# Reordering the post-attention (second norm and FFN) work across four engine streams (Pool, PE, ACT and DVE) of the pipelined adaLN block, with new slot positions for the fill work

A Trainium2 kernel in raw Bass, reviewed for correctness before it was run.

## The reference

~~~python
import numpy as np
import jax
import jax.numpy as jnp
def _softmax(x, axis=-1):
    return jax.nn.softmax(x, axis=axis)
def _gelu(x):
    return jax.nn.gelu(x, approximate=True)
def _silu(x):
    return jax.nn.silu(x)
def _sigmoid(x):
    return jax.nn.sigmoid(x)
def _layernorm(x, axis=-1, eps=1e-05):
    m = jnp.mean(x, axis=axis, keepdims=True)
    v = jnp.var(x, axis=axis, keepdims=True)
    return (x - m) / jnp.sqrt(v + eps)
def _scatter_add(tgt, idx, src, axis=0):
    return tgt.at[idx].add(src)
def _segment_sum(src, seg, n):
    return jax.ops.segment_sum(src, seg, n)
kernel_name = 'mk_adaln_d1_jaxref_r4_8d4f0b'
def setup_inputs(seed: int=0):
    np.random.seed(seed)
    _w = jnp.asarray
    def _L0_attn_setup():
        import jax, jax.numpy as jnp
        import numpy as np
        import math
        B, L, D, H = (2, 512, 256, 16)
        def _log_sparse_mask(L):
            m = np.zeros((L, L), dtype=bool)
            for i in range(L):
                for k in range(int(math.log2(i + 1)) + 1):
                    j = i - 2 ** k
                    if j >= 0:
                        m[i, j] = True
                m[i, i] = True
            return m
        key = jax.random.key(seed)
        ks = jax.random.split(key, 9)
        s = 0.02
        return {'x': jax.random.normal(ks[0], (B, L, D), dtype=jnp.float32), 'Wq': jax.random.normal(ks[1], (D, D), dtype=jnp.float32) * s, 'bq': jnp.zeros((D,), dtype=jnp.float32), 'Wk': jax.random.normal(ks[2], (D, D), dtype=jnp.float32) * s, 'bk': jnp.zeros((D,), dtype=jnp.float32), 'Wv': jax.random.normal(ks[3], (D, D), dtype=jnp.float32) * s, 'bv': jnp.zeros((D,), dtype=jnp.float32), 'Wo': jax.random.normal(ks[4], (D, D), dtype=jnp.float32) * s, 'bo': jnp.zeros((D,), dtype=jnp.float32)}
    _L0_attn_in = _L0_attn_setup()
    def _L0_ffn_setup():
        import jax, jax.numpy as jnp
        import numpy as np
        BLOCK_SIZE = 32
        FP6_E2M3_MAX = 7.5
        def _build_fp6_e2m3_grid():
            vals = set()
            for bits in range(64):
                s = bits >> 5 & 1
                e = bits >> 3 & 3
                m = bits & 7
                v = m / 8.0 if e == 0 else (1.0 + m / 8.0) * 2.0 ** (e - 1)
                vals.add(-v if s else v)
            return np.array(sorted(vals), dtype=np.float32)
        _GRID = jnp.asarray(_build_fp6_e2m3_grid())
        def _nearest_on_grid(x, grid):
            idx = jnp.clip(jnp.searchsorted(grid, x), 0, grid.shape[0] - 1)
            idx_lo = jnp.maximum(idx - 1, 0)
            v_hi = grid[idx]
            v_lo = grid[idx_lo]
            return jnp.where(jnp.abs(x - v_lo) <= jnp.abs(x - v_hi), v_lo, v_hi)
        def _mx_quantize(t, eps=1e-30):
            rows, K = t.shape
            blocks = t.reshape(rows, K // BLOCK_SIZE, BLOCK_SIZE)
            scales = jnp.maximum(jnp.max(jnp.abs(blocks), axis=-1) / FP6_E2M3_MAX, eps)
            q = _nearest_on_grid(blocks / scales[..., None], _GRID)
            return (q, scales)
        key = jax.random.key(seed)
        k1, k2, k3 = jax.random.split(key, 3)
        x = jax.random.normal(k1, (8, 2048, 256), dtype=jnp.float32)
        weight = jax.random.normal(k2, (256, 256), dtype=jnp.float32) * 0.02
        bias = jax.random.normal(k3, (256,), dtype=jnp.float32) * 0.02
        return {'x': x, 'weight': weight, 'bias': bias}
    _L0_ffn_in = _L0_ffn_setup()
    _L0_c = _w((lambda *s: np.random.randn(*s).astype(np.float32) * 0.05)(8, 256))
    _L0_wmod = _w((lambda *s: np.random.randn(*s).astype(np.float32) * 0.05)(256, 6 * 256) * 256 ** (-0.5))
    _d = {'L0_attn_x': _L0_attn_in['x'], 'L0_attn_Wq': _L0_attn_in['Wq'], 'L0_attn_bq': _L0_attn_in['bq'], 'L0_attn_Wk': _L0_attn_in['Wk'], 'L0_attn_bk': _L0_attn_in['bk'], 'L0_attn_Wv': _L0_attn_in['Wv'], 'L0_attn_bv': _L0_attn_in['bv'], 'L0_attn_Wo': _L0_attn_in['Wo'], 'L0_attn_bo': _L0_attn_in['bo'], 'L0_ffn_weight': _L0_ffn_in['weight'], 'L0_ffn_bias': _L0_ffn_in['bias'], 'L0_c': _L0_c, 'L0_wmod': _L0_wmod}
    _x0 = _d['L0_attn_x']
    _d['L0_attn_x'] = jax.random.normal(jax.random.fold_in(jax.random.key(seed), 1), (8, 512, 256), dtype=_x0.dtype)
    del _x0
    return _d
def reference(L0_attn_x, L0_attn_Wq, L0_attn_bq, L0_attn_Wk, L0_attn_bk, L0_attn_Wv, L0_attn_bv, L0_attn_Wo, L0_attn_bo, L0_ffn_weight, L0_ffn_bias, L0_c, L0_wmod):
    def _L0_attn_ref(x, Wq, bq, Wk, bk, Wv, bv, Wo, bo):
        import jax, jax.numpy as jnp
        import numpy as np
        import math
        B, L, D, H = (2, 512, 256, 16)
        def _log_sparse_mask(L):
            m = np.zeros((L, L), dtype=bool)
            for i in range(L):
                for k in range(int(math.log2(i + 1)) + 1):
                    j = i - 2 ** k
                    if j >= 0:
                        m[i, j] = True
                m[i, i] = True
            return m
        Bx, Lx, Dx = x.shape
        dh = Dx // H
        scale = math.sqrt(dh)
        mask = jnp.asarray(_log_sparse_mask(Lx))
        q = (x @ Wq.T + bq).reshape(Bx, Lx, H, dh)
        k = (x @ Wk.T + bk).reshape(Bx, Lx, H, dh)
        v = (x @ Wv.T + bv).reshape(Bx, Lx, H, dh)
        raw = jnp.einsum('blhd,bmhd->bhlm', q, k)
        scores = jnp.where(mask, raw, 0.0) / scale
        attn = jax.nn.softmax(scores, axis=-1)
        out = jnp.einsum('bhlm,bmhd->blhd', attn, v).reshape(Bx, Lx, Dx)
        return out @ Wo.T + bo
    def _L0_ffn_ref(x, weight, bias):
        import jax, jax.numpy as jnp
        import numpy as np
        BLOCK_SIZE = 32
        FP6_E2M3_MAX = 7.5
        def _build_fp6_e2m3_grid():
            vals = set()
            for bits in range(64):
                s = bits >> 5 & 1
                e = bits >> 3 & 3
                m = bits & 7
                v = m / 8.0 if e == 0 else (1.0 + m / 8.0) * 2.0 ** (e - 1)
                vals.add(-v if s else v)
            return np.array(sorted(vals), dtype=np.float32)
        _GRID = jnp.asarray(_build_fp6_e2m3_grid())
        def _nearest_on_grid(x, grid):
            idx = jnp.clip(jnp.searchsorted(grid, x), 0, grid.shape[0] - 1)
            idx_lo = jnp.maximum(idx - 1, 0)
            v_hi = grid[idx]
            v_lo = grid[idx_lo]
            return jnp.where(jnp.abs(x - v_lo) <= jnp.abs(x - v_hi), v_lo, v_hi)
        def _mx_quantize(t, eps=1e-30):
            rows, K = t.shape
            blocks = t.reshape(rows, K // BLOCK_SIZE, BLOCK_SIZE)
            scales = jnp.maximum(jnp.max(jnp.abs(blocks), axis=-1) / FP6_E2M3_MAX, eps)
            q = _nearest_on_grid(blocks / scales[..., None], _GRID)
            return (q, scales)
        batch_shape = x.shape[:-1]
        in_features = x.shape[-1]
        x2 = x.astype(jnp.float32).reshape(-1, in_features)
        w2 = weight.astype(jnp.float32)
        xq, xs = _mx_quantize(x2)
        wq, ws = _mx_quantize(w2)
        xd = (xq * xs[..., None]).reshape(x2.shape)
        wd = (wq * ws[..., None]).reshape(w2.shape)
        out = xd @ wd.T + bias
        return out.reshape(*batch_shape, -1)
    x = L0_attn_x
    mod = (_silu(L0_c) @ L0_wmod).reshape(L0_c.shape[0], 6, 1, -1)
    sa, ca, ga, sb, cb, gb = (mod[:, 0], mod[:, 1], mod[:, 2], mod[:, 3], mod[:, 4], mod[:, 5])
    ga = (2 * (ga >= 0) - 1) * jnp.maximum(jnp.abs(ga), 0.25)
    gb = (2 * (gb >= 0) - 1) * jnp.maximum(jnp.abs(gb), 0.25)
    h = _layernorm(x, axis=-1) * (1 + ca) + sa
    x = x + ga * _L0_attn_ref(h, L0_attn_Wq, L0_attn_bq, L0_attn_Wk, L0_attn_bk, L0_attn_Wv, L0_attn_bv, L0_attn_Wo, L0_attn_bo)
    h = _layernorm(x, axis=-1) * (1 + cb) + sb
    x = x + gb * _L0_ffn_ref(h, L0_ffn_weight, L0_ffn_bias)
    return x
_drawn_inputs = setup_inputs
def setup_inputs(seed=0):
    import zlib
    import numpy as np
    out = dict(_drawn_inputs(seed))
    spreads = {'L0_attn_bq': (0.0, 0.8),
     'L0_attn_bk': (0.0, 0.8),
     'L0_attn_bv': (0.0, 0.8),
     'L0_attn_bo': (0.0, 0.33)}
    factors = {'L0_attn_Wq': 8.0,
     'L0_attn_Wk': 8.0,
     'L0_attn_Wv': 8.0,
     'L0_attn_Wo': 7.093,
     'L0_ffn_bias': 8.0}
    for name, (base, spread) in spreads.items():
        noise = np.random.default_rng([zlib.crc32(name.encode()), seed]).standard_normal(out[name].shape)
        drawn = base * np.exp(spread * noise) if base else spread * noise
        out[name] = jnp.asarray(drawn.astype(out[name].dtype))
    for name, factor in factors.items():
        out[name] = (out[name] * factor).astype(out[name].dtype)
    return out
~~~

## The kernel before

This version passed the check below.

Parts that the change does not touch are left out, as marked.

~~~python
from contextlib import ExitStack
import concourse.bass as bass
from concourse import mybir
ALU = mybir.AluOpType
ACT = mybir.ActivationFunctionType
F32 = mybir.dt.float32
F32R = mybir.dt.float32r
F8 = mybir.dt.float8e4
I32 = mybir.dt.int32
AX_X = mybir.AxisListType.X
P = 128
HEADS = 16
LN_EPS = 1e-5
BLOCK = 32
FP6_MAX = 7.5
MX_EPS = 1e-30
TO_E4M3 = 64.0
TIE_DOWN = -(2.0 ** -21) / TO_E4M3
def adaln_block(nc, x, wq, bq, wk, bk, wv, bv, wo, bo, wf, bf, cond, wmod, out):
    B, L, D = x.shape
    NT = L // P
    NC = D // P
    DH = D // HEADS
    HC = HEADS // NC
    INV_SCALE = 1.0 / float(DH) ** 0.5
    NB = D // BLOCK
    MODS = wmod.shape[1] // D
    assert P % DH == 0 and L == 512 and D == 256
    OFFS = [0]
    while 2 * max(OFFS[-1], 1) < L or OFFS[-1] == 0:
        OFFS.append(max(1, 2 * OFFS[-1]))
    NO = len(OFFS)
    assert NO == 10
    SLOT = [2 * (n % 4) + n // 4 for n in range(8)] + [8, 10]
    NS = 11
    REST = NS
    SLOTS = NS + 1
    SCOL = 192
    CHUNKS = SLOTS // 4
    QK_POOL = [3, 6, 7, 9]
    QK_DVE = [n for n in range(NO) if n not in QK_POOL]
    V_EARLY = 2
    V_AT, HT_AT, XDT_AT, FFN_AT, SUM_AT = [0, 0, 1, 2], 3, 7, [9, 9, 9, 10], [5, 6, 10]
    QK_AT = {0: [2], 1: [4], 2: [5], 3: [8]}
    QUANT_AT, DEQUANT_AT = 3, 5
    PV_POOL = [0, 2, 4, 6, 8]
    PV_DVE = [n for n in range(NO) if n not in PV_POOL]
    ORDER = [0, 1, REST] + list(range(2, NO))
    SETS = [[0, 1, 2, 3], [4, 5, 6, 7], [8, 9]]
    GABO, GA, GB, GBBF, CB, SB = range(6)
    NROWS, NATT = 6, 2
    rows_dram = nc.dram_tensor("mod_rows", [B, NROWS, D], F32, kind="Internal")
    cols_dram = nc.dram_tensor("mod_cols", [B, P, 2 * NC], F32, kind="Internal")
    with ExitStack() as ctx:
        def sb(name, shape, dt=F32):
            return ctx.enter_context(nc.sbuf_tensor(name, shape, dt))
        def sem(name):
            return ctx.enter_context(nc.semaphore(name))
        ps01, ps23, ps45, ps67 = (ctx.enter_context(nc.psum_tensor(f"ps{i}", [P, 2, 512], F32)) for i in range(4))
        ident = sb("ident", [P, P])
        sel_sum = sb("sel_sum", [P, 2, NC, 32])
        sel_bc = sb("sel_bc", [P, 4, NC, P], F32R)
        tie = sb("tie", [P, 1])
        minus_half = sb("minus_half", [P, NT])
        w_raw = sb("w_raw", [P, 5, NC, D])
        wT = sb("wT", [P, 5, NC, D])
        bias_rows = sb("bias_rows", [3 * NC, P])
        bias_cols = sb("bias_cols", [P, 3 * NC])
        wf_amax = sb("wf_amax", [P, NC * NB])
        wf_scale = sb("wf_scale", [P, NC * NB])
        wf_inv = sb("wf_inv", [P, NC * NB])
        wf_q = sb("wf_q", [P, NC * D], F8)
        cond_sb = sb("cond_sb", [B, D])
        cond_e = sb("cond_e", [B, D])
        cond_r = sb("cond_r", [B, D])
        silu = sb("silu", [B, D])
        siluT = sb("siluT", [P, NC, B])
        pv_sums = sb("pv_sums", [P, 3, NC, L])
        acc, acc_pool, pv_dve = (pv_sums[:, i] for i in range(3))
        wmod_sb = pv_sums[:, :, :, :].rearrange("p a c l -> p (a c l)").rearrange("p (k n) -> p k n", k=NC)
        pv_pool = sb("pv_pool", [P, 2, NC, L])
        mod = pv_pool[0:B, :, :, :].rearrange("p a c l -> p (a c l)")[:, 0:MODS * D].rearrange("b (m n) -> b m n", n=D)
        brow = sb("brow", [B, 2, D])
        sgn = sb("sgn", [B, 2, D])
        mag = sb("mag", [B, 2, D])
        rows8 = sb("rows8", [B, NROWS, D])
        cols8 = sb("cols8", [P, B, 2 * NC])
        rows_att = sb("rows_att", [P, NATT, D])
        rows_ffn = sb("rows_ffn", [P, NROWS - NATT, D])
        cols = sb("cols", [P, 2 * NC])
        x_in = sb("x_in", [P, NT, D])
        x_norm = sb("x_norm", [P, NT, D])
        hT = sb("hT", [P, NC, L])
        qT = sb("qT", [P, NC, L])
        kT = sb("kT", [P, NC, L])
        v_next = sb("v_next", [P, NC, L])
        sel_bc_f = v_next[:, :, :].rearrange("p c (s q) -> p c s q", q=P).rearrange("p c s q -> p (c s) q") \
            .rearrange("p (s c) q -> p s c q", c=NC)
        vT = sb("vT", [P, NC, L])
        v_sum = sb("v_sum", [P, NC])
        sum1, negmean1, sq1, var1, rstd1, shift1 = (sb(nm, [P, NT]) for nm in
                                                    ("sum1", "negmean1", "sq1", "var1", "rstd1", "shift1"))
        stats2 = sb("stats2", [P, NT, 6])
# ... lines 104 to 204 left out
        CONST_SUM = 5 + 4 * NC
        CONST_BC = CONST_SUM + 3
        CONST_ALL = CONST_BC + NO - 1
        SETUP_COLS, SETUP_ROWS = 12, 19
        NLN1, NRS1, NLN2, NRS2 = 3, 2, 3, 2
        NPOST = 3
        NSM = 5
        TILE = [(t // 2, (t % 2) * D) for t in range(NT)]
        QK_N, QP_N, PV_N = len(QK_DVE), len(QK_POOL), NO
        PP_N, PD_N = len(PV_POOL), len(PV_DVE)
# ... lines 215 to 232 left out
        def _(sp):
# ... lines 234 to 254 left out
            def col_loads(b):
                sp.wait_ge(s_hT, b)
                sp.dma_start(cols[:, :], cols_dram.ap()[b]).then_inc(s_cols, 16)
            def step(b, ahead, pre, post):
                if ahead:
                    loads(b + 3)
                if post:
                    sp.wait_ge(s_x1b, b)
                    sp.wait_ge(s_wfg, b)
# ... lines 264 to 266 left out
                if ahead:
                    col_loads(b + 3)
                if post:
                    sp.wait_ge(s_outb, b)
                    sp.dma_start(out[b - 1].rearrange("(t p) c -> p t c", p=P), outb[:, :, :]).then_inc(s_out, 16)
                if pre:
                    sp.wait_ge(s_wog, b + 1)
                    sp.wait_ge(s_xrb, b + 1)
# ... lines 275 to 290 left out
        def _(pool):
# ... lines 292 to 329 left out
                pool.wait_ge(s_rowsa, 16 * b + 16)
                pool.wait_ge(s_xres, 16 * b + 16)
                if not first(b):
                    pool.wait_ge(s_xrp, b)
                nc.gpsimd.tensor_tensor(x_res_b[:, :, :], x_res[:, :, :],
                                        rows_att[:, GABO:GABO + 1, :].broadcast_to([P, NT, D]),
                                        ALU.add).then_inc(s_xrb, 1)
            def ffn_row(i):
                return rows_ffn[:, i - NATT:i - NATT + 1, :]
            def gate_ffn(b):
                if not first(b):
                    pool.wait_ge(s_ffp, b)
                nc.gpsimd.tensor_tensor(wf_g[:, :, :], wT[:, 4, :, :],
                                        ffn_row(GB).broadcast_to([P, NC, D]), ALU.mult).then_inc(s_wfg, 1)
            def rstd_before(b):
                pool.wait_ge(s_var1, b + 1)
                nc.gpsimd.tensor_tensor(rstd1[:, :], var1[:, :], minus_half[:, :], ALU.pow).then_inc(s_rs1, 1)
                pool.wait_ge(s_rs1, NRS1 * b + 1)
                nc.gpsimd.tensor_tensor(shift1[:, :], negmean1[:, :], rstd1[:, :], ALU.mult).then_inc(s_rs1, 1)
            def rstd_after(b):
                pool.wait_ge(s_var2, b + 1)
                nc.gpsimd.tensor_tensor(rstd2[:, :], var2[:, :], minus_half[:, :], ALU.pow).then_inc(s_rs2, 1)
                pool.wait_ge(s_rs2, NRS2 * b + 1)
                nc.gpsimd.tensor_tensor(shift2[:, :], negmean2[:, :], rstd2[:, :], ALU.mult).then_inc(s_rs2, 1)
            def qk_product(b, n):
                o = OFFS[n]
                if n == QK_POOL[0]:
                    pool.wait_ge(s_qk, 2 * NC * (b + 1))
                    if not first(b):
                        pool.wait_ge(s_sp, b)
                nc.gpsimd.tensor_tensor(prod[:, n, :, o:L], qT[:, :, o:L], kT[:, :, 0:L - o],
                                        ALU.mult).then_inc(s_prodp, 1)
            def bias_x1(b):
                pool.wait_ge(s_rowsf, 16 * b + 16)
                pool.wait_ge(s_x1, b + 1)
                nc.gpsimd.tensor_tensor(x1_b[:, :, :], x1[:, :, :], ffn_row(GBBF).broadcast_to([P, NT, D]),
                                        ALU.add).then_inc(s_x1b, 1)
            def modulate(b):
                pool.wait_ge(s_x1n, b + 1)
                nc.gpsimd.tensor_tensor(x1_norm[:, :, :], x1_norm[:, :, :], ffn_row(CB).broadcast_to([P, NT, D]),
                                        ALU.mult).then_inc(s_mod, 1)
                pool.wait_ge(s_mod, b + 1)
                nc.gpsimd.tensor_tensor(h2[:, :, :], x1_norm[:, :, :], ffn_row(SB).broadcast_to([P, NT, D]),
                                        ALU.add).then_inc(s_h2, 1)
            def pv_add(b, j):
                n = PV_POOL[j + 1]
                o = OFFS[n]
                pool.wait_ge(s_pv, PV_N * b + n + 1)
                if j:
                    pool.wait_ge(s_pvpool, (PP_N - 1) * b + j)
                nc.gpsimd.tensor_tensor(acc_pool[:, :, o:L], acc_pool[:, :, o:L], pv_pool[:, j % 2, :, o:L],
                                        ALU.add).then_inc(s_pvpool, 1)
            def step(b, norm, pre, main, post):
                if norm:
                    rstd_before(b + 2)
                if main:
                    bias_x(b)
                if pre:
                    for n in QK_POOL[:-1]:
                        qk_product(b + 1, n)
                if post:
                    rstd_after(b - 1)
                    bias_x1(b - 1)
                    modulate(b - 1)
                    gate_ffn(b - 1)
                if main:
                    pv_add(b, 0)
                if pre:
                    qk_product(b + 1, QK_POOL[-1])
                if main:
                    pv_add(b, 1)
                    gate_projection(b)
                    pv_add(b, 2)
                    pv_add(b, 3)
            iterations(pool, step)
        @block.tensor
        def _(pe):
            pe.wait_ge(s_const, 3)
            pe.wait_ge(s_cset, 3)
            for k in range(NC):
                mm = nc.tensor.transpose(ps23[:, 0, B * k:B * k + B], silu[:, P * k:P * k + P], ident[0:B, 0:B])
            mm.then_inc(s_pset, 1)
            pe.wait_ge(s_aset, 2)
            pe.wait_ge(s_wmod, 16)
            for j, dst in enumerate((ps45[0:B, 0, :], ps45[0:B, 1, :], ps67[0:B, 0, :])):
                for k in range(NC):
                    mm = nc.tensor.matmul(dst, siluT[:, k, :], wmod_sb[:, k, 512 * j:512 * j + 512],
                                          start=(k == 0), stop=(k == NC - 1))
            mm.then_inc(s_pset, 1)
            pe.wait_ge(s_cset, 5)
            for j in range(2 * NC):
                mm = nc.tensor.transpose(ps23[:, 1, B * j:B * j + B], mod[:, j // NC, P * (j % NC):P * (j % NC) + P],
                                         ident[0:B, 0:B])
            pe.wait_ge(s_small, 96)
            mm = nc.tensor.transpose(ps23[:, 1, 64:64 + 3 * NC], bias_rows[:, :], ident[0:3 * NC, 0:3 * NC])
            mm.then_inc(s_pset, 1)
            pe.wait_ge(s_wld, 80)
            for i in range(5):
                if i == 4:
                    pe.wait_ge(s_cset, 11)
                if i >= 2:
                    pe.wait_ge(s_wTe, i - 1)
                ps = (ps01, ps67)[i % 2]
                if i == 1:
                    pe.wait_ge(s_cset, 4)
                for k in range(NC):
                    for c in range(NC):
                        mm = nc.tensor.transpose(ps[:, k, P * c:P * c + P], w_raw[:, i, c, P * k:P * k + P],
                                                 ident[:, :])
                mm.then_inc(s_pset, 1)
            def h_transposes(b):
                pe.wait_ge(s_xnorm, b + 1)
                if first(b):
                    pe.wait_ge(s_wTe, 5)
                else:
                    pe.wait_ge(s_vn, b)
                for t in range(NT):
                    for c in range(NC):
                        mm = nc.tensor.transpose(ps01[:, c, P * t:P * t + P], x_norm[:, t, P * c:P * c + P],
                                                 ident[:, :])
                mm.then_inc(s_hTp, 1)
            def qk(b, j):
# ... lines 452 to 473 left out
            def head_sums(b, which, norm):
                pe.wait_ge(s_prod, QK_N * b + sum(n <= max(SETS[which]) for n in QK_DVE))
                pe.wait_ge(s_prodp, QP_N * b + sum(n <= max(SETS[which]) for n in QK_POOL))
                if which == 0:
                    if first(b):
# ... lines 479 to 489 left out
                if which == 2:
                    mm.then_inc(s_sp, 1)
            def scores_by_token(b, post):
                pe.wait_ge(s_s, 2 * b + 2)
                if post:
                    pe.wait_ge(s_outb, b - 1)
                for t in range(NT):
# ... lines 497 to 500 left out
                mm.then_inc(s_T, 1)
            def weight_rows(b, post):
                pe.wait_ge(s_lo, b + 1)
                for j in range(CHUNKS):
                    if j == 2 and post:
                        pe.wait_ge(s_x1, b)
                    dst = (ps45[:, 0, :], ps45[:, 1, :], ps67[:, 0, :])[j]
# ... lines 508 to 512 left out
                    mm.then_inc(s_wrp, 1)
            def broadcast(b, k):
                s = REST if ORDER[k] == REST else SLOT[ORDER[k]]
                ps = (ps45, ps67)[k % 2]
                if k == 0 and first(b):
                    pe.wait_ge(s_selbc, 1)
                if k == 2 or k == 3:
                    pe.wait_ge(s_pv, PV_N * b + k - 1)
                if k == 4:
                    pe.wait_ge(s_acc0, b + 1)
                if k >= 5:
                    pe.wait_ge(s_pv, PV_N * b + k - 2)
                pe.wait_ge(s_wr, CHUNKS * b + max(s // 4 + 1, min(k + 2, CHUNKS)))
                for c in range(NC):
                    mm = nc.tensor.matmul(ps[:, c, :], sel_bc[:, s % 4, c, :], w_rows[:, s // 4, :],
                                          start=True, stop=True)
                mm.then_inc(s_bc, 1)
            def add_rows(ps, rows_in):
                for k2 in range(2):
                    mm = nc.tensor.matmul(ps[:, k2, :].rearrange("p (t c) -> p t c", c=D), ident[:, :],
                                          rows_in[:, 2 * k2:2 * k2 + 2, :], start=True, stop=False,
                                          skip_group_check=True)
                return mm
            def residual(b):
                pe.wait_ge(s_xrb, b + 1)
                pe.wait_ge(s_pv, PV_N * b + ORDER[NO - 1] + 1)
                add_rows(ps67, x_res_b).then_inc(s_xrp, 1)
            def project(b):
                pe.wait_ge(s_o, b + 1)
                pe.wait_ge(s_wog, b + 1)
                for t, (k2, col) in enumerate(TILE):
                    for k in range(NC):
                        mm = nc.tensor.matmul(ps67[:, k2, col:col + D], acc[:, k, P * t:P * t + P], wo_g[:, k, :],
                                              start=False, stop=(k == NC - 1), skip_group_check=True)
                mm.then_inc(s_yp, 1)
            def xd_transposes(b, pre):
                pe.wait_ge(s_xd, b + 1)
                if pre:
                    pe.wait_ge(s_qk, 2 * NC * (b + 3))
                for t in range(NT):
                    for c in range(NC):
                        mm = nc.tensor.transpose(ps23[:, c, P * t:P * t + P], xd[:, t, P * c:P * c + P], ident[:, :])
                mm.then_inc(s_xdTp, 1)
            def ffn(b, t):
                if t == 0:
                    pe.wait_ge(s_xdT, b + 1)
                    pe.wait_ge(s_wfg, b + 1)
                    pe.wait_ge(s_x1b, b + 1)
                    if not first(b):
                        pe.wait_ge(s_out, 16 * b)
                    add_rows(ps23, x1_b)
                k2, col = TILE[t]
                for k in range(NC):
                    mm = nc.tensor.matmul(ps23[:, k2, col:col + D], xdT[:, k, P * t:P * t + P], wf_g[:, k, :],
                                          start=False, stop=(k == NC - 1), skip_group_check=True)
                if t == NT - 1:
                    mm.then_inc(s_ffp, 1)
            def step(b, norm, pre, main, post):
                if pre:
                    for j in range(2 * NC):
                        qk(b + 1, j)
                if post:
                    project(b - 1)
                if pre:
                    for i in range(V_EARLY):
                        v_piece(b + 1, i)
                if main:
                    weight_rows(b, post)
                fill = [[] for _ in ORDER]
                if pre:
                    for i in range(V_EARLY, NC * NC):
                        fill[V_AT[i]] += [lambda i=i: v_piece(b + 1, i)]
                if norm:
                    fill[HT_AT] += [lambda: h_transposes(b + 2)]
                if post:
                    fill[XDT_AT] += [lambda: xd_transposes(b - 1, pre)]
                    for t in range(NT):
                        fill[FFN_AT[t]] += [lambda t=t: ffn(b - 1, t)]
                if pre:
                    for i in range(3):
                        fill[SUM_AT[i]] += [lambda i=i: head_sums(b + 1, i, norm)]
                for k in range(len(ORDER)):
                    if main:
                        broadcast(b, k)
                    for f in fill[k]:
                        f()
                if main:
                    residual(b)
                if pre:
                    scores_by_token(b + 1, post)
            iterations(pe, step)
        def evacuate_qk(act, b, j):
            act.wait_ge(s_qkp, 2 * NC * b + j + 1)
            if j == 0 and first(b):
                act.wait_ge(s_cset, SETUP_COLS)
            nc.scalar.activation((qT, kT)[j // NC][:, j % NC, :], (ps01, ps23)[j // NC][:, j % NC, :], ACT.Identity,
                                 bias=bias_cols[:, j:j + 1]).then_inc(s_qk, 1)
        def evacuate_v(act, b):
            if not first(b):
                act.wait_ge(s_acc0, b)
            act.wait_ge(s_vp, b + 1)
            for c in range(NC):
                ins = nc.scalar.activation(v_next[:, c, :], ps01[:, c, :], ACT.Identity,
                                           bias=bias_cols[:, 2 * NC + c:2 * NC + c + 1],
                                           accum_out=v_sum[:, c:c + 1])
            ins.then_inc(s_vn, 1)
        @block.scalar
        def _(act):
            act.wait_ge(s_small, 96)
            nc.scalar.activation(cond_e[:, :], cond_sb[:, :], ACT.Exp, scale=-1.0).then_inc(s_aset, 1)
            act.wait_ge(s_pset, 1)
            nc.scalar.activation(siluT[:, :, :], ps23[:, 0, 0:NC * B].rearrange("p (k b) -> p k b", b=B),
                                 ACT.Copy).then_inc(s_aset, 1)
            for i in range(5):
                act.wait_ge(s_pset, 4 + i)
                ps = (ps01, ps67)[i % 2]
                nc.scalar.activation(wT[:, i, :, :], ps[:, :, 0:D], ACT.Copy).then_inc(s_wTe, 1)
                if i == 0:
                    act.wait_ge(s_const, CONST_BC)
                    nc.scalar.activation(sel_bc[:, :, :, :], sel_bc_f[:, :, :, :], ACT.Copy).then_inc(s_selbc, 1)
            def norm(src, dst, rstd, shift, done):
# ... lines 634 to 639 left out
                if not first(b):
                    act.wait_ge(s_hTp, b)
                for t in range(NT):
                    ins = nc.scalar.activation(x_norm[:, t, :], x_in[:, t, :], ACT.Identity,
                                               accum_out=sum1[:, t:t + 1])
                ins.then_inc(s_ln1, 1)
                act.wait_ge(s_ln1, NLN1 * b + 1)
                nc.scalar.activation(negmean1[:, :], sum1[:, :], ACT.Copy, scale=-1.0 / D).then_inc(s_ln1, 1)
                act.wait_ge(s_ln1, NLN1 * b + 2)
                for t in range(NT):
                    ins = nc.scalar.activation(x_norm[:, t, :], x_in[:, t, :], ACT.Square, bias=negmean1[:, t:t + 1],
                                               accum_out=sq1[:, t:t + 1])
                ins.then_inc(s_ln1, 1)
                act.wait_ge(s_ln1, NLN1 * b + 3)
                nc.scalar.activation(var1[:, :], sq1[:, :], ACT.Copy, scale=1.0 / D, bias=LN_EPS).then_inc(s_var1, 1)
            def norm_before(b):
                act.wait_ge(s_rs1, NRS1 * (b + 1))
                norm(x_in, x_norm, rstd1, shift1, s_xnorm)
            def evacuate_x1(b):
                act.wait_ge(s_yp, b + 1)
                if not first(b):
                    act.wait_ge(s_x1b, b)
                nc.scalar.activation(x1[:, :, :], by_token(ps67), ACT.Copy).then_inc(s_x1, 1)
            def result(b):
                act.wait_ge(s_ffp, b + 1)
                nc.scalar.activation(outb[:, :, :], by_token(ps23), ACT.Copy).then_inc(s_outb, 1)
            def norm_after(b):
                act.wait_ge(s_x1, b + 1)
                act.wait_ge(s_rs2, NRS2 * (b + 1))
                if not first(b):
                    act.wait_ge(s_h2, b)
                norm(x1, x1_norm, rstd2, shift2, s_x1n)
            def h_modulated(b):
                act.wait_ge(s_hTp, b + 1)
                act.wait_ge(s_cols, 16 * b + 16)
                if not first(b):
                    act.wait_ge(s_vp, b)
                for c in range(NC):
                    ins = nc.scalar.activation(hT[:, c, :], ps01[:, c, :], ACT.Identity,
                                               scale=cols[:, NC + c:NC + c + 1], bias=cols[:, c:c + 1])
                ins.then_inc(s_hT, 1)
            def step(b, norm, pre, main, post):
                if norm:
                    statistics_before(b + 2)
                if post and not (isinstance(b, int) and b == 1):
                    result(b - 2)
                if main:
                    act.wait_ge(s_sp, b + 1)
                    nc.scalar.activation(s_sb[:, :], ps01[:, 0, :], ACT.Copy).then_inc(s_s, 1)
                    nc.scalar.activation(s2_sb[:, :], ps01[0:64, 1, :], ACT.Copy).then_inc(s_s, 1)
                    act.wait_ge(s_vn, b + 1)
                    if not first(b):
                        act.wait_ge(s_pv, PV_N * b)
                    nc.scalar.activation(vT[:, :, :], v_next[:, :, :], ACT.Copy).then_inc(s_v, 1)
                    act.wait_ge(s_max, b + 1)
                    nc.scalar.activation(em[:, :, :], mx0[:, :, :], ACT.Exp, scale=-INV_SCALE).then_inc(s_em, 1)
                    act.wait_ge(s_d, b + 1)
                    nc.scalar.activation(e[:, :, :, :], d[:, :, :, :], ACT.Exp, scale=INV_SCALE).then_inc(s_e, 1)
                if pre:
                    for j in range(2 * NC):
                        evacuate_qk(act, b + 1, j)
                if main:
                    act.wait_ge(s_w, b + 1)
                    nc.scalar.activation(w_split[:, :, :, 0, :], w[:, :, :, :], ACT.Copy).then_inc(s_hi, 1)
                if norm:
                    norm_before(b + 2)
                if post:
                    evacuate_x1(b - 1)
                if main:
                    for j in range(CHUNKS):
                        act.wait_ge(s_wrp, CHUNKS * b + j + 1)
                        src = (ps45[:, 0, :], ps45[:, 1, :], ps67[:, 0, :])[j]
                        nc.scalar.activation(w_rows[:, j, :], src, ACT.Copy).then_inc(s_wr, 1)
                if post:
                    norm_after(b - 1)
                if main:
                    act.wait_ge(s_bc, (NO + 1) * b + ORDER.index(REST) + 1)
                    for c in range(NC):
                        ins = nc.scalar.activation(acc[:, c, :], ps45[:, c, :], ACT.Copy, scale=v_sum[:, c:c + 1])
                    ins.then_inc(s_acc0, 1)
                if pre:
                    evacuate_v(act, b + 1)
                if norm:
                    h_modulated(b + 2)
                if post:
                    act.wait_ge(s_const, 3)
                    act.wait_ge(s_z, b)
                    nc.scalar.activation(q8[:, :], zq[:, :], ACT.Identity, bias=tie[:, 0:1],
                                         saturate=False).then_inc(s_q8, 1)
                    act.wait_ge(s_xdTp, b)
                    for c in range(NC):
                        ins = nc.scalar.activation(xdT[:, c, :], ps23[:, c, :], ACT.Copy)
                    ins.then_inc(s_xdT, 1)
            iterations(act, step)
            result(B - 1)
        @block.vector
        def _(dve):
            def chain(s, per, b):
                k = [0]
                def link(ins):
                    k[0] += 1
                    ins.then_inc(s, 1)
                    dve.wait_ge(s, per * b + k[0])
                return link, k
            link, k = chain(s_cset, 0, 0)
            dve.wait_ge(s_aset, 1)
            link(nc.vector.tensor_scalar(cond_e[:, :], cond_e[:, :], 1.0, None, ALU.add))
            link(nc.vector.reciprocal(cond_r[:, :], cond_e[:, :]))
            link(nc.vector.tensor_tensor(silu[:, :], cond_sb[:, :], cond_r[:, :], ALU.mult))
            dve.wait_ge(s_pset, 2)
            mod_flat = mod[:, :, :].rearrange("b m n -> b (m n)")
            nc.vector.tensor_copy(mod_flat[:, 0:1024], ps45[0:B, :, :].rearrange("b k n -> b (k n)"))
            link(nc.vector.tensor_copy(mod_flat[:, 1024:1536], ps67[0:B, 0, :]))
            link(nc.vector.tensor_scalar(mod[:, 1, :], mod[:, 1, :], 1.0, None, ALU.add))
            dve.wait_ge(s_wld, 80)
            dve.wait_ge(s_const, 3)
            wf_b = w_raw[:, 4, :, :].rearrange("p c (g k) -> p (c g) k", k=BLOCK)
            wf_qb = wf_q[:, :].rearrange("p (g k) -> p g k", k=BLOCK)
            link(nc.vector.tensor_reduce(wf_amax[:, :], wf_b, AX_X, ALU.max, apply_absolute_value=True))
            link(nc.vector.tensor_scalar(wf_scale[:, :], wf_amax[:, :], TO_E4M3 / FP6_MAX, TO_E4M3 * MX_EPS,
                                         ALU.mult, ALU.max))
            link(nc.vector.reciprocal(wf_inv[:, :], wf_scale[:, :]))
            link(nc.vector.tensor_tensor(wf_b, wf_b, over(wf_inv[:, :], BLOCK), ALU.mult))
            link(nc.vector.tensor_scalar(wf_q[:, :], w_raw[:, 4, :, :].rearrange("p c k -> p (c k)"), TIE_DOWN, None,
                                         ALU.add, saturate=False))
            link(nc.vector.tensor_tensor(wf_b, wf_qb, over(wf_scale[:, :], BLOCK), ALU.mult))
# ... lines 766 to 780 left out
            assert k[0] == SETUP_ROWS
            def variance_after(b):
                link, k = chain(s_ln2, NLN2, b)
                dve.wait_ge(s_x1, b + 1)
# ... lines 785 to 795 left out
                assert k[0] == NLN2
            def qk_product(b, n):
                if n == QK_DVE[0]:
                    dve.wait_ge(s_qk, 2 * NC * (b + 1))
                    if not first(b):
# ... lines 801 to 851 left out
                link(nc.vector.tensor_tensor(w[:, :, 0:NS, :], e[:, :, :, :], per_head(em, NS), ALU.subtract))
                link(nc.vector.tensor_reduce(z_sum[:, :, :], w[:, :, 0:NS, :].rearrange("p t s h -> p t h s"), AX_X,
                                             ALU.add))
                link(nc.vector.scalar_tensor_tensor(out=z_all[:, :, :], in0=em[:, :, :], scalar=float(L),
                                                    in1=z_sum[:, :, :], op0=ALU.mult, op1=ALU.add))
                link(nc.vector.reciprocal(z_inv[:, :, :], z_all[:, :, :]))
                nc.vector.tensor_tensor(w[:, :, REST, :], em[:, :, :], z_inv[:, :, :], ALU.mult)
                nc.vector.tensor_tensor(w[:, :, 0:NS, :], w[:, :, 0:NS, :], per_head(z_inv, NS),
                                        ALU.mult).then_inc(s_w, 1)
                assert k[0] == NSM
            def softmax_low(b):
                dve.wait_ge(s_hi, b + 1)
                nc.vector.tensor_tensor(w_split[:, :, :, 1, :], w[:, :, :, :],
                                        w_split[:, :, :, 0, :].bitcast(F32), ALU.subtract).then_inc(s_lo, 1)
            def pv(b, between):
                link, k = chain(s_pvadd, PD_N, b)
                jp = 0
                for n in range(NO):
                    o = OFFS[n]
                    k_pos = ORDER.index(n)
                    ps = (ps45, ps67)[k_pos % 2]
                    dve.wait_ge(s_bc, (NO + 1) * b + k_pos + 1)
                    if n == 0:
                        dve.wait_ge(s_v, b + 1)
                        dst = acc_pool
                        if not first(b):
                            dve.wait_ge(s_o, b)
                    elif n in PV_POOL:
                        dst = pv_pool[:, jp % 2]
                        if jp >= 2:
                            dve.wait_ge(s_pvpool, (PP_N - 1) * b + jp - 1)
                        jp += 1
                    else:
                        dst = pv_dve
                    dst = dst[:, :, :]
                    nc.vector.tensor_tensor(dst[:, :, o:L], ps[:, :, o:L], vT[:, :, 0:L - o],
                                            ALU.mult).then_inc(s_pv, 1)
                    between(n)
                    if n in PV_DVE:
                        if n == PV_DVE[0]:
                            dve.wait_ge(s_acc0, b + 1)
                        dve.wait_ge(s_pv, PV_N * b + n + 1)
                        link(nc.vector.tensor_tensor(acc[:, :, o:L], acc[:, :, o:L], pv_dve[:, :, o:L], ALU.add))
                dve.wait_ge(s_pvpool, (PP_N - 1) * (b + 1))
                nc.vector.tensor_tensor(acc[:, :, :], acc[:, :, :], acc_pool[:, :, :], ALU.add).then_inc(s_o, 1)
            def step(b, norm, pre, main, post):
                def between(n):
                    if pre:
                        for m in QK_AT.get(n, []):
                            qk_product(b + 1, m)
                    if post and n == QUANT_AT:
                        block_maxima(b - 1)
                        quantise(b - 1)
                    if post and n == DEQUANT_AT:
                        dequantise(b - 1)
                if main:
                    softmax_max(b)
                    softmax_weights(b)
                if pre:
                    qk_product(b + 1, QK_DVE[0])
                if main:
                    softmax_low(b)
                if pre:
                    qk_product(b + 1, QK_DVE[1])
                if post:
                    variance_after(b - 1)
                if main:
                    pv(b, between)
                else:
                    for n in range(NO):
                        between(n)
            iterations(dve, step)
_INS = ["L0_attn_x", "L0_attn_Wq", "L0_attn_bq", "L0_attn_Wk", "L0_attn_bk", "L0_attn_Wv", "L0_attn_bv", "L0_attn_Wo",
        "L0_attn_bo", "L0_ffn_weight", "L0_ffn_bias", "L0_c", "L0_wmod"]
def kernel(**inputs):
    import numpy as np
    import concourse.bacc as bacc
    from concourse.bass_utils import run_bass_kernel_spmd
    nc = bacc.Bacc("TRN2", target_bir_lowering=False, num_devices=1)
    arrays, args = {}, []
    for name in _INS:
        a = np.ascontiguousarray(inputs[name])
        arrays[f"in_{name}"] = a
        args.append(nc.dram_tensor(f"in_{name}", a.shape, mybir.dt.from_np(a.dtype), kind="ExternalInput").ap())
    out = nc.dram_tensor("out_x", arrays["in_L0_attn_x"].shape, F32, kind="ExternalOutput").ap()
    adaln_block(nc, *args, out)
    r = run_bass_kernel_spmd(nc, [arrays], core_ids=[0])
    return r.results[0]["out_x"]
~~~

## The change

The change pulls the critical chain of the post stage forward. Projection, `x1` evacuation, variance, `rstd_after` and `modulate` now run before work that is less urgent, such as the QK products and `bias_x1`. Quantised activations are then ready sooner, so dequantisation, the `xd` transposes and the FFN matmuls move to earlier broadcast slots. The arithmetic is unchanged; only the order within each engine's queue differs.

~~~diff
--- before.py
+++ after.py
@@ -39,11 +39,11 @@
     CHUNKS = SLOTS // 4
     QK_POOL = [3, 6, 7, 9]
     QK_DVE = [n for n in range(NO) if n not in QK_POOL]
     V_EARLY = 2
-    V_AT, HT_AT, XDT_AT, FFN_AT, SUM_AT = [0, 0, 1, 2], 3, 7, [9, 9, 9, 10], [5, 6, 10]
+    V_AT, HT_AT, XDT_AT, FFN_AT, SUM_AT = [0, 0, 1, 2], 3, 6, [8, 8, 9, 9], [5, 7, 10]
     QK_AT = {0: [2], 1: [4], 2: [5], 3: [8]}
-    QUANT_AT, DEQUANT_AT = 3, 5
+    QUANT_AT, DEQUANT_AT = 3, 4
     PV_POOL = [0, 2, 4, 6, 8]
     PV_DVE = [n for n in range(NO) if n not in PV_POOL]
     ORDER = [0, 1, REST] + list(range(2, NO))
     SETS = [[0, 1, 2, 3], [4, 5, 6, 7], [8, 9]]
@@ -384,14 +384,20 @@
                     rstd_before(b + 2)
                 if main:
                     bias_x(b)
                 if pre:
-                    for n in QK_POOL[:-1]:
+                    pass
+                if post:
+                    rstd_after(b - 1)
+                if pre:
+                    qk_product(b + 1, QK_POOL[0])
+                if post:
+                    modulate(b - 1)
+                if pre:
+                    for n in QK_POOL[1:-1]:
                         qk_product(b + 1, n)
                 if post:
-                    rstd_after(b - 1)
                     bias_x1(b - 1)
-                    modulate(b - 1)
                     gate_ffn(b - 1)
                 if main:
                     pv_add(b, 0)
                 if pre:
@@ -567,13 +573,13 @@
                                           start=False, stop=(k == NC - 1), skip_group_check=True)
                 if t == NT - 1:
                     mm.then_inc(s_ffp, 1)
             def step(b, norm, pre, main, post):
+                if post:
+                    project(b - 1)
                 if pre:
                     for j in range(2 * NC):
                         qk(b + 1, j)
-                if post:
-                    project(b - 1)
                 if pre:
                     for i in range(V_EARLY):
                         v_piece(b + 1, i)
                 if main:
@@ -694,18 +700,18 @@
                     act.wait_ge(s_max, b + 1)
                     nc.scalar.activation(em[:, :, :], mx0[:, :, :], ACT.Exp, scale=-INV_SCALE).then_inc(s_em, 1)
                     act.wait_ge(s_d, b + 1)
                     nc.scalar.activation(e[:, :, :, :], d[:, :, :, :], ACT.Exp, scale=INV_SCALE).then_inc(s_e, 1)
+                if post:
+                    evacuate_x1(b - 1)
                 if pre:
                     for j in range(2 * NC):
                         evacuate_qk(act, b + 1, j)
                 if main:
                     act.wait_ge(s_w, b + 1)
                     nc.scalar.activation(w_split[:, :, :, 0, :], w[:, :, :, :], ACT.Copy).then_inc(s_hi, 1)
                 if norm:
                     norm_before(b + 2)
-                if post:
-                    evacuate_x1(b - 1)
                 if main:
                     for j in range(CHUNKS):
                         act.wait_ge(s_wrp, CHUNKS * b + j + 1)
                         src = (ps45[:, 0, :], ps45[:, 1, :], ps67[:, 0, :])[j]
@@ -906,16 +912,15 @@
                         dequantise(b - 1)
                 if main:
                     softmax_max(b)
                     softmax_weights(b)
+                if post:
+                    variance_after(b - 1)
+                if main:
+                    softmax_low(b)
                 if pre:
                     qk_product(b + 1, QK_DVE[0])
-                if main:
-                    softmax_low(b)
-                if pre:
                     qk_product(b + 1, QK_DVE[1])
-                if post:
-                    variance_after(b - 1)
                 if main:
                     pv(b, between)
                 else:
                     for n in range(NO):
~~~

## The check

The check is the build for the chip, then a run in the instruction-level simulator with its race detector on. The run must end, and the outputs must be finite and agree with the reference within bounds. The ways it can end:

A. it passes
B. a data race: two accesses to the same memory (SBUF, PSUM or DRAM) that nothing orders, a PSUM bank conflict among them
C. a semaphore race: a wait that different increments can meet, or an increment or clear that is not ordered with a wait and can change what the wait sees
D. deadlock or hang: instructions wait on each other for ever, whether the build finds the cycle, the simulator stops, or the run times out
E. NaN or inf turns up in an output or on the way
F. wrong values: finite, but they differ from the reference by more than the check allows
G. a read of memory that was never written or still holds another tile's data, or an access out of bounds
H. the build refuses the kernel: no space, an operand or instruction that the hardware rules do not allow, or a check of the builder such as low-precision accumulation
I. the chip stops the program with an error

## The review, before the run

Each engine runs its own queue, so every move must keep the waits that earlier instructions supplied to later ones. The risks below are in order.

**1. `rows_ffn`, Pool (least trusted).**
- The row tile is one buffer, refilled for each batch, and `s_rowsf` marks its arrival. Its three readers are `bias_x1`, `modulate` and `gate_ffn`.
- Only `bias_x1` holds `pool.wait_ge(s_rowsf, 16 * b + 16)`. The old order `bias_x1`, `modulate`, `gate_ffn` let that one wait cover all three.
- The new order runs `modulate(b - 1)` before `bias_x1(b - 1)`. `modulate` waits only for `s_x1n` and `s_mod`, yet it reads `ffn_row(CB)` and `ffn_row(SB)`.
- In step 1, `modulate(0)` runs with no `s_rowsf` wait done at all; it needs 16. In step 8, `modulate(7)` needs 128, and the last wait passed was 112, in `bias_x1(6)`.

Indirect ordering does not close this:
- `s_x1n` comes from `norm_after`, which waits for `s_x1`, `s_rs2` and `s_h2`. Those lead back to `s_yp`, `s_o`, `s_wog`, `s_xrb` and `s_var2`. No visible link waits for `s_rowsf` at the needed count.
- `bias_x(b)` waits for `s_rowsa` and `s_xres`, which belong to other DMAs. The Trainium skill's "DMA: Bandwidth & Descriptors" says DMAs on the same queue do not complete in order, and that of the values a DMA's semaphore takes only the full count means that its data has landed.
- Even first-in, first-out credit would not help at the end. The refill for batch 7 must follow SP's `s_x1b` and `s_wfg` waits of step 7, and step 8 has no `bias_x`.

In simulated time the rows probably arrive long before the read, so values would likely be right. The write and the read are still unordered.

**2. `rows_ffn` overwrite.** SP waits for `s_x1b` and `s_wfg`. `gate_ffn` is still the last reader in Pool order, so this is safe.

**3. `x1`, `var2`, `rstd2`.**
- `evacuate_x1` waits for `s_x1b`. `rstd_after`, which waits for `s_var2`, still precedes `bias_x1`, so the DVE reads of the old `x1` are covered.
- `variance_after(b-1)` waits for `s_x1`, which follows `norm_after(b-2)` on ACT. Safe.

**4. `h2`, `x1_norm`.** `norm_after` waits for `s_h2`. The `h2` rewrite follows `s_o` of the previous step through `project` and `x1`, hence after the old quantise. Safe.

**5. `ps67`.** `residual(b-1)` is followed by `project(b-1)` with no other writer between. `weight_rows` still waits for `s_x1` before chunk 2. Safe.

**6. `ps23`.** `xd_transposes` waits for `s_qk` when `pre`. `ffn` waits for `s_xdT`. `scores_by_token` waits for `s_outb`. Safe at slots 6, 8 and 9.

**7. Deadlock.**
- PE `project` before `qk` matches ACT `evacuate_x1` before `evacuate_qk`. `project` needs only `s_o` and `s_wog` of the previous step.
- DVE `variance_after` needs `s_x1`, which ACT gives right after `e`. `softmax_low` needs `s_hi`, which needs PE `qk` but no DVE product of this step.
- Pool `modulate` needs `norm_after`, reached through `s_lo` and `s_wrp`. Neither needs the Pool products now placed behind it.
- `dequantise` at n=4 needs broadcast position 5 and `q8`. `q8` follows `h_modulated`, which needs PE slot 3. `xd_transposes` at slot 6 comes later. No cycle.

**8. Product counts.** `head_sums` 0 needs 3 DVE and 1 Pool product. `head_sums` 1 at slot 7 needs 5 and 3, and Pool issues 6 and 7 before `pv_add`. `head_sums` 2 needs 6 and 4. `QK_POOL[0]` and `QK_DVE[0]`, which carry the `s_qk` and `s_sp` waits, are still issued first.

**9. Drain steps.** Step 7 has no `pre` and step 8 only `post`. `result(6)`, the `s_out` wait of 112 and `result(7)` all resolve.

**10. Shapes, dtypes, numerics.** Unchanged.

The remaining doubt is whether an omitted line waits for `s_rowsf` elsewhere, or the detector credits some other path.

Chances: A 11%, B 80%, C 2%, D 3%, E 1%, F 1%, G 1%, H 0.5%, I 0.5%.

Forecast: B

## The result

The version failed with a data race.

~~~text
RaceCondition: Single-core race (core 0)
READ(rows_ffn) without proper synchronization with prior op WRITE(rows_ffn) that updates ffn_rows_loaded to 128, but this READ only waited on ffn_rows_loaded >= 112. The prior op is SDMA packets on HWDGE queue of SP (qSPDynamicHW) engines 0,1,2,3,4,5,6,7,8,9,10,11,12,13,14,15 (#59 on engine 0).
Prior Instruction I-166 :  SP DMACopy wait:S[h2_ready]>=7 out=[dt.float32@rows_ffn_set:[[1024, 128], [1, 1024]]] in=[dt.float32@mod_rows_set+11264:[[0, 128], [1, 1024]]] queue=qSPDynamicHW mode=Copy oob_is_err=True cce_op=AluOpType.bypass single_packet=False ant_dge_precooked=True  update:S[ffn_rows_loaded]+=16
Current Instruction I-453 :  PL TensorTensor wait:S[x1_norm_ready]>=8 out=[dt.float32@x1_norm_set:[[1024, 128], [1, 1024]]] in=[dt.float32@x1_norm_set:[[1024, 128], [1, 1024]], dt.float32@rows_ffn_set+512:[[1024, 128], [0, 4], [1, 256]]] op=AluOpType.mult  update:S[x1_norm_scaled]++1
~~~

## The repair

A later version passed the same check. Against the failing version:

~~~diff
--- before.py
+++ after.py
@@ -354,23 +354,23 @@
             def qk_product(b, n):
                 o = OFFS[n]
                 if n == QK_POOL[0]:
                     pool.wait_ge(s_qk, 2 * NC * (b + 1))
                     if not first(b):
                         pool.wait_ge(s_sp, b)
                 nc.gpsimd.tensor_tensor(prod[:, n, :, o:L], qT[:, :, o:L], kT[:, :, 0:L - o],
                                         ALU.mult).then_inc(s_prodp, 1)
             def bias_x1(b):
-                pool.wait_ge(s_rowsf, 16 * b + 16)
                 pool.wait_ge(s_x1, b + 1)
                 nc.gpsimd.tensor_tensor(x1_b[:, :, :], x1[:, :, :], ffn_row(GBBF).broadcast_to([P, NT, D]),
                                         ALU.add).then_inc(s_x1b, 1)
             def modulate(b):
+                pool.wait_ge(s_rowsf, 16 * b + 16)
                 pool.wait_ge(s_x1n, b + 1)
                 nc.gpsimd.tensor_tensor(x1_norm[:, :, :], x1_norm[:, :, :], ffn_row(CB).broadcast_to([P, NT, D]),
                                         ALU.mult).then_inc(s_mod, 1)
                 pool.wait_ge(s_mod, b + 1)
                 nc.gpsimd.tensor_tensor(h2[:, :, :], x1_norm[:, :, :], ffn_row(SB).broadcast_to([P, NT, D]),
                                         ALU.add).then_inc(s_h2, 1)
             def pv_add(b, j):
                 n = PV_POOL[j + 1]
                 o = OFFS[n]
@@ -378,20 +378,18 @@
                 if j:
                     pool.wait_ge(s_pvpool, (PP_N - 1) * b + j)
                 nc.gpsimd.tensor_tensor(acc_pool[:, :, o:L], acc_pool[:, :, o:L], pv_pool[:, j % 2, :, o:L],
                                         ALU.add).then_inc(s_pvpool, 1)
             def step(b, norm, pre, main, post):
                 if norm:
                     rstd_before(b + 2)
                 if main:
                     bias_x(b)
-                if pre:
-                    pass
                 if post:
                     rstd_after(b - 1)
                 if pre:
                     qk_product(b + 1, QK_POOL[0])
                 if post:
                     modulate(b - 1)
                 if pre:
                     for n in QK_POOL[1:-1]:
                         qk_product(b + 1, n)
~~~

## Which parts matter

Each of these was run through the same check:

- only the part of the repair at lines 363 to 363 (from `pool.wait_ge(s_rowsf, 16 * b + 16)`) of the failing version: failed with a data race, as before
- only the part of the repair at lines 368 to 368 (from `pool.wait_ge(s_x1n, b + 1)`) of the failing version: passed the check
- only the part of the repair at lines 387 to 388 (from `if pre:`) of the failing version: failed with a data race, as before

## Why

`rows_ffn` is one buffer per core. SP refills it by DMA for each batch, and three Pool functions read it: `modulate` (rows `CB` and `SB`), `bias_x1` (row `GBBF`) and `gate_ffn` (row `GB`). Among the lines shown, only one wait on Pool is on the refill's own semaphore: `pool.wait_ge(s_rowsf, 16 * b + 16)`, at the head of `bias_x1`.

Before the change, the post part ran `rstd_after`, `bias_x1`, `modulate`, `gate_ffn`. Pool took the wait first, and the two later readers inherited it from queue order. The change put `modulate(b - 1)` ahead of `bias_x1(b - 1)`. The first instruction of `modulate` then had only `pool.wait_ge(s_x1n, b + 1)` of its own, and in the lines shown that wait does not lead back to the row DMA.

The tool message fits this number by number:
- The read is offset 512 into `rows_ffn`. `CB` is 4 and `NATT` is 2, so `ffn_row(CB)` starts at (4 − 2) × 256 = 512. The op is a multiply into `x1_norm` that increments `x1_norm_scaled`, so this is the first instruction of `modulate`.
- Its wait, `S[x1_norm_ready]>=8`, is `b + 1` for batch 7.
- The write reads `mod_rows` from element 11264. One batch holds 6 × 256 = 1536 elements, and 7 × 1536 + 2 × 256 = 11264, so it loads batch 7. It brings the count to 16 × 7 + 16 = 128.
- The highest count Pool had waited for was 112 = 16 × 6 + 16, in `bias_x1(6)` one step earlier.

Batch 7 is handled in step 8, which has only the post part. Pool runs `rstd_after(7)`, `modulate(7)`, `bias_x1(7)`, `gate_ffn(7)`. The wait for 128 comes one function too late.

The `SB` read in the second instruction of `modulate` lacks the wait in the same way. The report names only the `CB` read.

The repair moves the wait from `bias_x1` to the head of `modulate`. The run of parts decides which lines matter:
- Adding `pool.wait_ge(s_rowsf, 16 * b + 16)` in `modulate` passes alone. This is the cure. It waits for the full completion count of the DMA that fills the row, so the read is ordered after the write rather than hidden from the checker. `bias_x1` and `gate_ffn` come later in the same queue and are covered.
- Deleting the wait from `bias_x1` alone still races. With the new wait in place it only removes a duplicate.
- Deleting `if pre:` / `pass` alone still races. It is tidying.

The other moves on PE, ACT and DVE, and the new slot numbers, stay in the passing version, so none of them had to be undone.

The evidence does not settle why the report falls on batch 7. In the lines shown, `modulate(0)` also had no `s_rowsf` wait before it. Earlier batches may have been ordered by another path, for example through later DMAs whose semaphores Pool does wait for in `bias_x`. Nor does any run show whether the values of the failing version were wrong.

## On a chip

The missing order is real on a chip: the Trainium skill's "DMA: Bandwidth & Descriptors" says that, of the values a DMA's semaphore takes, only the full count means that all its data has landed, and Pool never waited for that count before `modulate(7)`. If the load were late, `modulate` could scale and shift with another batch's rows, in whole or in part, and nothing in the kernel would report it. By its wait, `S[h2_ready]>=7`, the load is issued in step 7, and it is read in step 8, so it may well arrive in time; no chip run is shown.

## The review in hindsight

The forecast and the cause were both right. The deciding step was to list the three readers of `rows_ffn`, note that "Only `bias_x1` holds `pool.wait_ge(s_rowsf, 16 * b + 16)`", and put numbers on the last trip: "`modulate(7)` needs 128, and the last wait passed was 112, in `bias_x1(6)`". The tool printed exactly those two counts.

The review also tested the escape route before trusting the finding. It followed `s_x1n` back through its producers and found no visible wait on the row DMA. It then observed that step 8 has no `bias_x`, so no later DMA wait on Pool could stand in for the missing one. The report landing on batch 7 agrees with that.

Its first example, `modulate(0)` needing 16, was not the read reported. The doubt it left, whether an omitted line waits for `s_rowsf`, was closed for batch 7 by the report itself, which says that the read had only waited for 112.

## What to carry to other kernels

When a change reorders functions within one engine's queue, list for each moved reader the waits it was getting from the functions that used to run before it. A wait inside one function often covers its later neighbours silently, so after a reorder check that it still comes before whichever reader now runs first. Count the last semaphore value passed against the value needed, including the drain step, where fewer functions run and accidental cover can vanish.
